# Re-staggering the software pipelines of the score pass and the node pass: stage order and lags on DVE, PE, Pool and ACT

A Trainium2 kernel in raw Bass, reviewed for correctness before it was run.

## The reference

~~~python
import numpy as np
import jax
import jax.numpy as jnp
def _softmax(x, axis=-1):
    return jax.nn.softmax(x, axis=axis)
def _gelu(x):
    return jax.nn.gelu(x, approximate=True)
def _silu(x):
    return jax.nn.silu(x)
def _sigmoid(x):
    return jax.nn.sigmoid(x)
def _layernorm(x, axis=-1, eps=1e-05):
    m = jnp.mean(x, axis=axis, keepdims=True)
    v = jnp.var(x, axis=axis, keepdims=True)
    return (x - m) / jnp.sqrt(v + eps)
def _scatter_add(tgt, idx, src, axis=0):
    return tgt.at[idx].add(src)
def _segment_sum(src, seg, n):
    return jax.ops.segment_sum(src, seg, n)
kernel_name = 'mk_gnn_preln_d2_gnn_r64_068601'
def setup_inputs(seed: int=0):
    np.random.seed(seed)
    _w = jnp.asarray
    def _rec_inputs():
        import jax
        import jax.numpy as jnp
        _gk = jax.random.key(seed)
        x = -0.000202 + 1 * jax.random.normal(jax.random.fold_in(_gk, 1), (100000, 128), jnp.float32)
        src = jax.random.randint(jax.random.fold_in(_gk, 2), (50000,), 0, 100000, jnp.int32)
        dst = jax.random.randint(jax.random.fold_in(_gk, 3), (50000,), 0, 100000, jnp.int32)
        _o = jnp.argsort(dst, stable=True)
        src = src[_o]
        dst = dst[_o]
        edge_type_64 = jax.random.randint(jax.random.fold_in(_gk, 13), (50000,), 0, 64, jnp.int32)
        return (x, src, dst, edge_type_64)
    x, src, dst, edge_type_64 = _rec_inputs()
    def _L0_gnn_setup():
        import jax, jax.numpy as jnp
        import numpy as np
        N_NODES = 50000
        N_EDGES = 12500
        C_IN = 128
        HID = 128
        C_OUT = 128
        def _glorot(key, shape):
            fan_in, fan_out = shape
            lim = (6.0 / (fan_in + fan_out)) ** 0.5
            return jax.random.uniform(key, shape, jnp.float32, -lim, lim)
        def _edge_conv(x, src, dst, W1, b1, W2, b2, n_nodes):
            xi = x[dst]
            xj = x[src]
            m = jnp.concatenate([xi, xj - xi], axis=-1)
            h = jax.nn.relu(m @ W1 + b1) @ W2 + b2
            agg = jax.ops.segment_max(h, dst, num_segments=n_nodes)
            return jnp.where(jnp.isfinite(agg), agg, 0.0)
        key = jax.random.key(seed)
        ks = jax.random.split(key, 8)
        x = jax.random.normal(ks[0], (N_NODES, C_IN), jnp.float32)
        edge_index = jax.random.randint(ks[1], (2, N_EDGES), 0, N_NODES, jnp.int32)
        return {'x': x, 'edge_index': edge_index, 'W1_in': _glorot(ks[2], (2 * C_IN, HID)), 'b1_in': jnp.zeros((HID,), jnp.float32), 'W2_in': _glorot(ks[3], (HID, HID)), 'b2_in': jnp.zeros((HID,), jnp.float32), 'W1_hid': _glorot(ks[4], (2 * HID, HID)), 'b1_hid': jnp.zeros((HID,), jnp.float32), 'W2_hid': _glorot(ks[5], (HID, HID)), 'b2_hid': jnp.zeros((HID,), jnp.float32), 'W1_out': _glorot(ks[6], (2 * HID, HID)), 'b1_out': jnp.zeros((HID,), jnp.float32), 'W2_out': _glorot(ks[7], (HID, C_OUT)), 'b2_out': jnp.zeros((C_OUT,), jnp.float32)}
    _L0_gnn_all = _L0_gnn_setup()
    _L0_gnn_in = {k: v for k, v in _L0_gnn_all.items() if k in ('W1_in', 'b1_in', 'W2_in', 'b2_in', 'W1_hid', 'b1_hid', 'W2_hid', 'b2_hid', 'W1_out', 'b1_out', 'W2_out', 'b2_out')}
    del _L0_gnn_all
    def _L1_gnn_setup():
        import jax, jax.numpy as jnp
        import numpy as np
        from jax import lax
        EMBED_DIM = 128
        N_RELATIONS = 64
        N_ENTITIES = 100000
        N_EDGES = 9375
        key = jax.random.key(seed)
        k1, k2, k3, k4, k5, k6 = jax.random.split(key, 6)
        entity_emb = jax.random.normal(k1, (N_ENTITIES, EMBED_DIM), dtype=jnp.float32)
        heads = jax.random.randint(k2, (N_EDGES,), 0, N_ENTITIES)
        rels = jax.random.randint(k3, (N_EDGES,), 0, N_RELATIONS)
        tails = jax.random.randint(k4, (N_EDGES,), 0, N_ENTITIES)
        rel_embed_weight = 0.01 * jax.random.normal(k5, (N_RELATIONS, EMBED_DIM), dtype=jnp.float32)
        xavier = float(np.sqrt(6.0 / (EMBED_DIM + EMBED_DIM)))
        W = jax.random.uniform(k6, (EMBED_DIM, EMBED_DIM), dtype=jnp.float32, minval=-xavier, maxval=xavier)
        return {'entity_emb': entity_emb, 'rel_embed_weight': rel_embed_weight, 'W': W, 'heads': heads, 'rels': rels, 'tails': tails}
    _L1_gnn_all = _L1_gnn_setup()
    _L1_gnn_in = {k: v for k, v in _L1_gnn_all.items() if k in ('rel_embed_weight', 'W')}
    del _L1_gnn_all
    return {'x': x, 'src': src, 'dst': dst, 'edge_type_64': edge_type_64, 'L0_gnn_W1_in': _L0_gnn_in['W1_in'], 'L0_gnn_b1_in': _L0_gnn_in['b1_in'], 'L0_gnn_W2_in': _L0_gnn_in['W2_in'], 'L0_gnn_b2_in': _L0_gnn_in['b2_in'], 'L0_gnn_W1_hid': _L0_gnn_in['W1_hid'], 'L0_gnn_b1_hid': _L0_gnn_in['b1_hid'], 'L0_gnn_W2_hid': _L0_gnn_in['W2_hid'], 'L0_gnn_b2_hid': _L0_gnn_in['b2_hid'], 'L0_gnn_W1_out': _L0_gnn_in['W1_out'], 'L0_gnn_b1_out': _L0_gnn_in['b1_out'], 'L0_gnn_W2_out': _L0_gnn_in['W2_out'], 'L0_gnn_b2_out': _L0_gnn_in['b2_out'], 'L1_gnn_rel_embed_weight': _L1_gnn_in['rel_embed_weight'], 'L1_gnn_W': _L1_gnn_in['W']}
def reference(x, src, dst, edge_type_64, L0_gnn_W1_in, L0_gnn_b1_in, L0_gnn_W2_in, L0_gnn_b2_in, L0_gnn_W1_hid, L0_gnn_b1_hid, L0_gnn_W2_hid, L0_gnn_b2_hid, L0_gnn_W1_out, L0_gnn_b1_out, L0_gnn_W2_out, L0_gnn_b2_out, L1_gnn_rel_embed_weight, L1_gnn_W):
    import jax
    import jax.numpy as jnp
    def _L0_gnn_ref(x, edge_index, W1_in, b1_in, W2_in, b2_in, W1_hid, b1_hid, W2_hid, b2_hid, W1_out, b1_out, W2_out, b2_out):
        import jax, jax.numpy as jnp
        import numpy as np
        N_NODES = 50000
        N_EDGES = 12500
        C_IN = 128
        HID = 128
        C_OUT = 128
        def _glorot(key, shape):
            fan_in, fan_out = shape
            lim = (6.0 / (fan_in + fan_out)) ** 0.5
            return jax.random.uniform(key, shape, jnp.float32, -lim, lim)
        def _edge_conv(x, src, dst, W1, b1, W2, b2, n_nodes):
            xi = x[dst]
            xj = x[src]
            m = jnp.concatenate([xi, xj - xi], axis=-1)
            h = jax.nn.relu(m @ W1 + b1) @ W2 + b2
            agg = jax.ops.segment_max(h, dst, num_segments=n_nodes)
            return jnp.where(jnp.isfinite(agg), agg, 0.0)
        src, dst = (edge_index[0], edge_index[1])
        n = x.shape[0]
        x = _edge_conv(x, src, dst, W1_in, b1_in, W2_in, b2_in, n)
        x = jax.nn.relu(x)
        x = _edge_conv(x, src, dst, W1_hid, b1_hid, W2_hid, b2_hid, n)
        x = jax.nn.relu(x)
        x = _edge_conv(x, src, dst, W1_out, b1_out, W2_out, b2_out, n)
        return x
    def _L1_gnn_ref(entity_emb, rel_embed_weight, W, heads, rels, tails):
        import jax, jax.numpy as jnp
        import numpy as np
        from jax import lax
        EMBED_DIM = 128
        N_RELATIONS = 64
        N_ENTITIES = 100000
        N_EDGES = 9375
        n_entities = entity_emb.shape[0]
        e_h = entity_emb[heads]
        e_t = entity_emb[tails]
        e_r = rel_embed_weight[rels]
        score = jnp.sum(e_t * jnp.tanh(e_h + e_r), axis=-1)
        score_exp = jnp.exp(score - lax.stop_gradient(jnp.max(score)))
        score_sum = jax.ops.segment_sum(score_exp, heads, num_segments=n_entities)
        attn = score_exp / (score_sum[heads] + 1e-10)
        agg = jax.ops.segment_sum(attn[:, None] * e_t, heads, num_segments=n_entities)
        out = (entity_emb + agg) @ W.T
        return jax.nn.leaky_relu(out, negative_slope=0.2)
    edge_index = jnp.stack([src, dst])
    h = jnp.maximum(_layernorm(x, axis=-1), 0.0)
    x = x + _L0_gnn_ref(h, edge_index, L0_gnn_W1_in, L0_gnn_b1_in, L0_gnn_W2_in, L0_gnn_b2_in, L0_gnn_W1_hid, L0_gnn_b1_hid, L0_gnn_W2_hid, L0_gnn_b2_hid, L0_gnn_W1_out, L0_gnn_b1_out, L0_gnn_W2_out, L0_gnn_b2_out)
    h = jnp.maximum(_layernorm(x, axis=-1), 0.0)
    x = x + _L1_gnn_ref(h, L1_gnn_rel_embed_weight, L1_gnn_W, src, edge_type_64, dst)
    return x
_drawn_inputs = setup_inputs
def setup_inputs(seed=0):
    import zlib
    import numpy as np
    out = dict(_drawn_inputs(seed))
    spreads = {'L0_gnn_b1_in': (0.0, 0.489),
     'L0_gnn_b2_in': (0.0, 0.372),
     'L0_gnn_b1_hid': (0.0, 0.315),
     'L0_gnn_b2_hid': (0.0, 0.1),
     'L0_gnn_b1_out': (0.0, 0.1),
     'L0_gnn_b2_out': (0.0, 0.1)}
    factors = {'L1_gnn_rel_embed_weight': 8.0}
    for name, (base, spread) in spreads.items():
        noise = np.random.default_rng([zlib.crc32(name.encode()), seed]).standard_normal(out[name].shape)
        drawn = base * np.exp(spread * noise) if base else spread * noise
        out[name] = jnp.asarray(drawn.astype(out[name].dtype))
    for name, factor in factors.items():
        out[name] = (out[name] * factor).astype(out[name].dtype)
    return out
~~~

## The kernel before

This version passed the check below.

Parts that the change does not touch are left out, as marked.

~~~python
import concourse.bass as bass
from concourse import mybir
from contextlib import ExitStack
F32 = mybir.dt.float32
I32 = mybir.dt.int32
ALU = mybir.AluOpType
ACT = mybir.ActivationFunctionType
AX = mybir.AxisListType
P = 128
TILES = 4
WIN = TILES * P
PIECE = 8
SUM_W = P + 4
SKIP = float(1 << 20)
HUGE = 3.0e38
EPS = 1e-5
RELATIONS = 64
def window(ap, w):
    return ap[bass.ds(w, 1)].rearrange("o p n -> (o p) n")
def hold(eng, go, sem, value):
    if not isinstance(value, int):
        value = eng.to_reg(value)
        eng.wait_ge(go, 1)
    eng.wait_ge(sem, value)
def later(i):
    return not isinstance(i, int) or i > 0
def in_steps(eng, count, unroll, *stages):
    deepest = max(lag for _, lag in stages)
    peeled = 1 + -(-deepest // unroll)
# ... lines 30 to 41 left out
def edge_conv_pass(nc, tag, consts, *, first, last, dst_row, table_in, x_rows, table_out, f_in, f_out,
# ... lines 43 to 47 left out
    with ctx:
        ctx.enter_context(nc.cleanup_on_exit())
        banks = consts["banks"]
        def sb(name, shape, dt=F32):
            return ctx.enter_context(nc.sbuf_tensor(f"{tag}_{name}", shape, dt))
        def sem(name):
            return nc.alloc_semaphore(f"{tag}_{name}")
# ... lines 55 to 114 left out
        def _(sp):
# ... lines 116 to 131 left out
            def store(i, s):
# ... lines 133 to 135 left out
                bulk(sp, n, bulk_done)
            in_steps(sp, windows, 2, (load, 0), (store, 4), *([(load_xd, 2)] if last else []))
            for s in (0, 1):
                sp.wait_ge(segmax_stored[s], 16 * rounds)
# ... lines 140 to 143 left out
        def _(pool):
# ... lines 145 to 157 left out
            def scatter(i, s):
# ... lines 159 to 161 left out
                for k in range(TILES):
                    pool.indirect_dma_start(
                        table_out[:, :], bass.IndirectOffsetOnAxis(ap=scatter_idx[s][:, k:k + 1], axis=0),
                        rows_out[s][:, k, :], None,
                        bounds_check=table_out.shape[0] - 1, oob_is_err=False).then_inc(scattered[s], 16)
            in_steps(pool, windows, 2, (gather, 0), (scatter, 3))
            for s in (0, 1):
                pool.wait_ge(scattered[s], 16 * TILES * rounds)
        @block.vector
        def _(dve):
            dve.wait_ge(weights_in, 5 * 16)
            nc.vector.tensor_tensor(wd[:, :], w1a[:, :], w1b[:, :], ALU.subtract).then_inc(wd_ready, 1)
            def next_indices(i, s):
                n = i * 2 + s
                if later(i):
# ... lines 177 to 181 left out
                ins.then_inc(gather_idx_ready, 1)
            def moments(i, s):
                n = i * 2 + s
                dve.wait_ge(gathered[s], 16 * gathers * (i + 1))
# ... lines 186 to 191 left out
                ins.then_inc(mean_var_ready, 1)
            def scale_and_shift(i, s):
                n = i * 2 + s
                dve.wait_ge(std_ready, n + 1)
                nc.vector.reciprocal(rstd[s][:, :], std[s][:, :]).then_inc(rstd_ready, 1)
                dve.wait_ge(rstd_ready, n + 1)
                nc.vector.scalar_tensor_tensor(shift[s][:, :], mean_var[s][:, :, 0], -1.0, rstd[s][:, :],
                                               ALU.mult, ALU.mult).then_inc(shift_ready, 1)
            def masks(i, s):
                n = i * 2 + s
                dve.wait_ge(drow_in[s], 16 * (i + 1))
                beside = drow[s][:, 2:] if backward else drow[s][:, :WIN]
                nc.vector.tensor_tensor(keep[s][:, :], drow[s][:, 1:WIN + 1], beside, ALU.is_equal).then_inc(keep_ready, 1)
                if last:
                    dve.wait_ge(keep_ready, n + 1)
                    nc.vector.tensor_scalar(penalty[s][:, :], keep[s][:, :], -1.0, HUGE, ALU.add, ALU.mult).then_inc(penalty_ready, 1)
            def spread(i, s):
                n = i * 2 + s
                dve.wait_ge(scan_in_loaded[s], 16 * (i + 1))
# ... lines 211 to 245 left out
            if first:
                in_steps(dve, windows, 2, (moments, 2), (maxima, 4), (scale_and_shift, 2), (rows, 4), (masks, 2),
                         (next_indices, 0))
            else:
                in_steps(dve, windows, 2, (maxima, 4), (rows, 4), (masks, 2), (spread, 2), (next_indices, 0))
        @block.scalar
        def _(act):
            act.wait_ge(weights_in, 5 * 16)
            def roots(i, s):
                n = i * 2 + s
                act.wait_ge(mean_var_ready, n + 1)
                nc.scalar.activation(std[s][:, :], mean_var[s][:, :, 1], ACT.Sqrt, bias=eps_col[:, :]).then_inc(std_ready, 1)
                act.dma_start(window(xd_stream, at(i, s)),
                              rows_in[s][:, TILES:, :].rearrange("p k f -> p (k f)")).then_inc(xd_stored[s], 16)
            def normalise(i, s):
                n = i * 2 + s
                act.wait_ge(shift_ready, n + 1)
# ... lines 263 to 289 left out
            if first:
                in_steps(act, windows, 2, (roots, 0), (layer2, 2), (layer1, 1), (normalise, 0), (move_x, 0))
            else:
                in_steps(act, windows, 2, (layer2, 2), (layer1, 1), (move_x, 0))
        @block.tensor
        def _(pe):
# ... lines 296 to 317 left out
            def layer2(i, s):
# ... lines 319 to 322 left out
                nc.tensor.matmul(ps_value[:, :], w2[:, :], hidden[s][:, :], start=True, stop=True).then_inc(value_summed, 1)
            def turn_maxima(i, s):
                n = i * 2 + s
                pe.wait_ge(segmax_ready, n + 1)
# ... lines 327 to 332 left out
            pe.wait_ge(wd_ready, 1)
            in_steps(pe, windows, 2, (layer2, 2), (layer1, 1), (turn_maxima, 2), (turn_x, 0))
def score_pass(nc, consts, *, dst_row, type_row, x1_table, f_in, xd_stream, et_stream, rel, scores, windows):
    ctx = ExitStack()
    with ctx:
        ctx.enter_context(nc.cleanup_on_exit())
        banks = consts["banks"]
        def sb(name, shape, dt=F32):
            return ctx.enter_context(nc.sbuf_tensor(f"sc_{name}", shape, dt))
        def sem(name):
            return nc.alloc_semaphore(f"sc_{name}")
        SIDES = 2 * TILES
# ... lines 345 to 355 left out
        U = 4
# ... lines 357 to 386 left out
        def _(sp):
# ... lines 388 to 408 left out
            def store(i, s):
                n, t, before, reused = names(i, s)
                hold(sp, go, normed_ready, n + 1)
                sp.dma_start(window(et_stream, at(i, s)),
                             normed[t][:, TILES:, :].rearrange("p k f -> p (k f)")).then_inc(et_stored[t], 16)
            in_steps(sp, windows, U, (load_destinations, 0), (load_maxima, 1), (load_xd, 2), (load_relations, 2), (store, 6))
            for t in (0, 1):
                sp.wait_ge(et_stored[t], 16 * (windows // 2))
        @block.gpsimd
        def _(pool):
            def gather(i, s):
# ... lines 420 to 423 left out
                for k in range(TILES):
                    pool.indirect_dma_start(
                        sides[s][:, k, :], None, x1_table[:, :],
                        bass.IndirectOffsetOnAxis(ap=gather_idx[t][:, k:k + 1], axis=0)).then_inc(gathered[t], 16)
            def roots(i, s):
                n, t, before, reused = names(i, s)
                hold(pool, go, var_ready, n + 1)
                nc.gpsimd.tensor_tensor(rstd[t][:, :], var_eps[t][:, :], consts["minus_half"][:, :], ALU.pow).then_inc(rstd_ready, 1)
            in_steps(pool, windows, U, (gather, 0), (roots, 2))
        @block.vector
        def _(dve):
            def next_indices(i, s):
                n, t, before, reused = names(i, s)
                if reused:
                    hold(dve, go, gathered[t], 16 * TILES * before)
                nc.vector.tensor_copy(gather_idx[t][:, :], consts["src_all"][:, bass.ds(at(i, s) * TILES, TILES)]).then_inc(gather_idx_ready, 1)
            def masks(i, s):
                n, t, before, reused = names(i, s)
                dve.wait_ge(drow_in[t], 16 * (before + 1))
                if reused:
                    dve.wait_ge(penalty_ready, n - 1)
                nc.vector.tensor_tensor(keep[t][:, :], drow[t][:, 1:WIN + 1], drow[t][:, 2:], ALU.is_equal).then_inc(keep_ready, 1)
            def relations(i, s):
                n, t, before, reused = names(i, s)
                dve.wait_ge(trow_in[t], 16 * (before + 1))
                if reused:
                    dve.wait_ge(arg_summed, n - 1)
                nc.vector.tensor_scalar(onehot[t][:, :], trow[t][:, :], relation_col[:, :], None, ALU.is_equal).then_inc(onehot_ready, 1)
            def spread(i, s):
                n, t, before, reused = names(i, s)
                dve.wait_ge(scan_in_loaded[t], 16 * (before + 1))
                dve.wait_ge(penalty_ready, n + 1)
                if reused:
                    dve.wait_ge(full_transposed, n - 1)
                if later(i) or s:
                    dve.wait_ge(full_ready, n)
                nc.vector.tensor_tensor_scan(full[t][:, ::-1], penalty[t][:, ::-1], scan_in[t][:, ::-1],
                                             full[1 - t][:, 0:1] if later(i) or s else 0.0,
                                             ALU.add, ALU.max).then_inc(full_ready, 1)
            def moments(i, s):
                n, t, before, reused = names(i, s)
                dve.wait_ge(full_transposed, n + 1)
                dve.wait_ge(xd_in[t], 16 * (before + 1))
                if later(i):
                    dve.wait_ge(normed_ready, n - (U - 1))
                nc.vector.tensor_tensor(sides[s][:, TILES:, :].rearrange("p k f -> p (k f)"), ps_full[t][:, :], xd[t][:, :],
                                        ALU.add).then_inc(xt_ready, 1)
                dve.wait_ge(gathered[t], 16 * TILES * (before + 1))
                for k in range(TILES):
                    nc.vector.bn_stats(stats[t][:, k, :], sides[s][:, k, :])
                dve.wait_ge(xt_ready, n + 1)
                for k in range(TILES, SIDES):
                    ins = nc.vector.bn_stats(stats[t][:, k, :], sides[s][:, k, :])
                ins.then_inc(stats_ready, 1)
                hold(dve, go, stats_ready, n + 1)
                for k in range(SIDES):
                    ins = nc.vector.bn_aggr(mean_var[t][:, k, :], stats[t][:, k, :])
                ins.then_inc(mean_var_ready, 1)
                dve.wait_ge(mean_var_ready, n + 1)
                if reused:
                    dve.wait_ge(rstd_ready, n - 1)
                nc.vector.tensor_scalar(var_eps[t][:, :], mean_var[t][:, :, 1], EPS, None, ALU.add).then_inc(var_ready, 1)
            def shifts(i, s):
                n, t, before, reused = names(i, s)
                dve.wait_ge(rstd_ready, n + 1)
                if reused:
                    dve.wait_ge(normed_ready, n - 1)
                nc.vector.scalar_tensor_tensor(shift[t][:, :], mean_var[t][:, :, 0], -1.0, rstd[t][:, :],
                                               ALU.mult, ALU.mult).then_inc(shift_ready, 1)
            def score(i, s):
                n, t, before, reused = names(i, s)
                dve.wait_ge(tanh_ready, n + 1)
                nc.vector.tensor_tensor(product[t][:, :, :].rearrange("p k f -> p (k f)"), tanh_sb[t][:, :],
                                        normed[t][:, TILES:, :].rearrange("p k f -> p (k f)"), ALU.mult).then_inc(product_ready, 1)
                hold(dve, go, product_ready, n + 1)
                nc.vector.tensor_reduce(scores[:, bass.ds(at(i, s) * TILES, TILES)], product[t][:, :, :], AX.X, ALU.add).then_inc(score_ready, 1)
            in_steps(dve, windows, U, (shifts, 5), (moments, 4), (masks, 2), (relations, 4), (spread, 3), (score, 6), (next_indices, 1))
        @block.scalar
        def _(act):
            def penalties(i, s):
                n, t, before, reused = names(i, s)
                act.wait_ge(keep_ready, n + 1)
                if reused:
                    act.wait_ge(full_ready, n - 1)
                nc.scalar.activation(penalty[t][:, :], keep[t][:, :], ACT.Identity, bias=consts["minus_huge"][:, :],
                                     scale=HUGE).then_inc(penalty_ready, 1)
            def normalise(i, s):
                n, t, before, reused = names(i, s)
                act.wait_ge(shift_ready, n + 1)
                if reused:
                    act.wait_ge(arg_summed, n - 1)
                    act.wait_ge(product_ready, n - 1)
                    act.wait_ge(et_stored[t], 16 * before)
                for k in range(SIDES):
                    ins = nc.scalar.activation(normed[t][:, k, :], sides[s][:, k, :], ACT.Relu,
                                               bias=shift[t][:, k:k + 1], scale=rstd[t][:, k:k + 1])
                ins.then_inc(normed_ready, 1)
            def tanhs(i, s):
                n, t, before, reused = names(i, s)
                act.wait_ge(arg_summed, n + 1)
                if reused:
                    act.wait_ge(product_ready, n - 1)
                nc.scalar.activation(tanh_sb[t][:, :], ps_arg[t][:, :], ACT.Tanh).then_inc(tanh_ready, 1)
            in_steps(act, windows, U, (tanhs, 4), (normalise, 3), (penalties, 0))
        @block.tensor
        def _(pe):
            def turn_maxima(i, s):
                n, t, before, reused = names(i, s)
                pe.wait_ge(full_ready, n + 1)
                if reused:
                    pe.wait_ge(xt_ready, n - 1)
                for k in range(TILES):
                    ins = nc.tensor.transpose(ps_full[t][:, k * P:(k + 1) * P], full[t][:, k * P:(k + 1) * P], ident[:, :])
                ins.then_inc(full_transposed, 1)
            def argument(i, s):
                n, t, before, reused = names(i, s)
                pe.wait_ge(normed_ready, n + 1)
                pe.wait_ge(onehot_ready, n + 1)
                if reused:
                    pe.wait_ge(tanh_ready, n - 1)
                nc.tensor.matmul(ps_arg[t][:, :], ident[:, :], normed[t][:, :TILES, :].rearrange("p k f -> p (k f)"),
                                 start=True, stop=False)
                for k in range(TILES):
                    ins = nc.tensor.matmul(ps_arg[t][:, k * P:(k + 1) * P], onehot[t][:, k * P:(k + 1) * P], rel_sb[:, :],
                                           start=False, stop=k == TILES - 1)
                ins.then_inc(arg_summed, 1)
            pe.wait_ge(rel_in, 16)
            in_steps(pe, windows, U, (argument, 2), (turn_maxima, 0))
def softmax_pass(nc, consts, *, scores, weights, edges_padded_from):
    ctx = ExitStack()
    with ctx:
        ctx.enter_context(nc.cleanup_on_exit())
        n = scores.shape[1]
        dst_sb = consts["dst_seg_all"]
        pad = ctx.enter_context(nc.sbuf_tensor("sm_pad", [P, n], F32))
        masked = ctx.enter_context(nc.sbuf_tensor("sm_masked", [P, n], F32))
        largest = ctx.enter_context(nc.sbuf_tensor("sm_largest", [P, 1], F32))
        largest_one = ctx.enter_context(nc.sbuf_tensor("sm_largest_one", [1, 1], F32))
        as_row, on_all = consts["banks"][0][0:1, :P], consts["banks"][1][:, 0:1]
        minus_largest = ctx.enter_context(nc.sbuf_tensor("sm_minus_largest", [P, 1], F32))
        masked_ready = nc.alloc_semaphore("sm_masked_ready")
        largest_ready = nc.alloc_semaphore("sm_largest_ready")
        row_ready = nc.alloc_semaphore("sm_row_ready")
        all_ready = nc.alloc_semaphore("sm_all_ready")
        minus_ready = nc.alloc_semaphore("sm_minus_ready")
        weights_ready = nc.alloc_semaphore("sm_weights_ready")
        go = consts["go"]
        block = ctx.enter_context(nc.Block())
        @block.vector
        def _(dve):
            nc.vector.tensor_scalar(pad[:, :], dst_sb[:, :], float(edges_padded_from), -HUGE, ALU.is_ge, ALU.mult).then_inc(masked_ready, 1)
            dve.wait_ge(masked_ready, 1)
            nc.vector.tensor_tensor(masked[:, :], scores[:, :], pad[:, :], ALU.add).then_inc(masked_ready, 1)
            dve.wait_ge(masked_ready, 2)
            nc.vector.tensor_reduce(largest[:, :], masked[:, :], AX.X, ALU.max).then_inc(largest_ready, 1)
            dve.wait_ge(row_ready, 1)
            nc.vector.tensor_reduce(largest_one[:, :], as_row[:, :], AX.X, ALU.max).then_inc(largest_ready, 1)
            dve.wait_ge(all_ready, 1)
            nc.vector.tensor_scalar(minus_largest[:, :], on_all[:, :], -1.0, None, ALU.mult).then_inc(minus_ready, 1)
        @block.tensor
        def _(pe):
            pe.wait_ge(largest_ready, 1)
            nc.tensor.transpose(as_row[:, :], largest[:, :], consts["ident"][:, :]).then_inc(row_ready, 1)
            pe.wait_ge(largest_ready, 2)
            nc.tensor.matmul(on_all[:, :], consts["ones"][0:1, 0, :P], largest_one[:, :], start=True, stop=True).then_inc(all_ready, 1)
        @block.scalar
        def _(act):
            act.wait_ge(minus_ready, 1)
            nc.scalar.activation(weights[:, :], masked[:, :], ACT.Exp, bias=minus_largest[:, :]).then_inc(weights_ready, 1)
def sum_pass(nc, consts, *, src_row, et_stream, sums_table, weights, windows):
    rounds = windows // 2
    ctx = ExitStack()
    with ctx:
        ctx.enter_context(nc.cleanup_on_exit())
        banks = consts["banks"]
        def sb(name, shape, dt=F32):
            return ctx.enter_context(nc.sbuf_tensor(f"sum_{name}", shape, dt))
        def sem(name):
            return nc.alloc_semaphore(f"sum_{name}")
        later_mask, spare_rows = consts["later_mask"], consts["spare_rows"]
        src_f = [sb(f"src_f{s}", [P, TILES]) for s in (0, 1)]
        srow = [sb(f"srow{s}", [P, WIN], I32) for s in (0, 1)]
        et = [sb(f"et{s}", [P, TILES, SUM_W]) for s in (0, 1)]
        wcol = [sb(f"wcol{s}", [P, TILES]) for s in (0, 1)]
        weighted = [sb(f"weighted{s}", [P, TILES, SUM_W]) for s in (0, 1)]
        equal = [sb(f"equal{s}", [P, TILES, WIN]) for s in (0, 1)]
        scrap = [sb(f"scrap{s}", [P, TILES, WIN], mybir.dt.bfloat16) for s in (0, 1)]
        n_later = [sb(f"n_later{s}", [P, TILES]) for s in (0, 1)]
        has_later = [sb(f"has_later{s}", [P, TILES]) for s in (0, 1)]
        to_spare = [sb(f"to_spare{s}", [P, TILES]) for s in (0, 1)]
# ... lines 614 to 731 left out
def node_pass(nc, consts, *, x1_table, sums_table, wt, out, nodes):
    rows = P * PIECE
    full_pieces = nodes // rows
    tail = (nodes - full_pieces * rows) // PIECE
    pieces = full_pieces + (1 if tail else 0)
    assert tail * PIECE == nodes - full_pieces * rows
    U = 6
    HALVES = PIECE // TILES
    ctx = ExitStack()
    with ctx:
        ctx.enter_context(nc.cleanup_on_exit())
        banks = consts["banks"]
        def sb(name, shape, slots):
            return [ctx.enter_context(nc.sbuf_tensor(f"n_{name}{s}", shape, F32)) for s in range(slots)]
        def sem(name):
            return nc.alloc_semaphore(f"n_{name}")
        ident, eps_col = consts["ident"], consts["eps"]
        wt_sb = sb("wt", [P, P], 1)[0]
        x1, sums = sb("x1", [P, PIECE, P], U), sb("sums", [P, PIECE, SUM_W], U)
        stats, mean_var = sb("stats", [P, PIECE, 6], 2), sb("mean_var", [P, PIECE, 2], 2)
        std, rstd, shift = sb("std", [P, PIECE], 2), sb("rstd", [P, PIECE], 2), sb("shift", [P, PIECE], 2)
        weight, rweight = sb("weight", [P, PIECE], 2), sb("rweight", [P, PIECE], 2)
        h, mean_agg, with_agg = sb("h", [P, PIECE, P], 2), sb("mean_agg", [P, PIECE, P], 2), sb("with_agg", [P, PIECE, P], 2)
        transposed, fifth = sb("transposed", [P, PIECE, P], 2), sb("fifth", [P, PIECE, P], 2)
        leaky, result = sb("leaky", [P, PIECE, P], 2), sb("result", [P, PIECE, P], 2)
        by_tile = [t[:, :].rearrange("p (k f) -> p k f", k=TILES) for t in banks]
        ps_t, ps_o = (by_tile[0:2], by_tile[2:4]), (by_tile[4:6], by_tile[6:8])
        wt_in = sem("wt_in")
        x1_in = [sem(f"x1_in{s}") for s in range(U)]
        sums_in = [sem(f"sums_in{s}") for s in range(U)]
        stored = [sem(f"stored{s}") for s in range(U)]
        stats_ready, mean_var_ready, std_ready, rstd_ready, shift_ready = (
            sem("stats_ready"), sem("mean_var_ready"), sem("std_ready"), sem("rstd_ready"), sem("shift_ready"))
        weight_ready, rweight_ready, h_ready = sem("weight_ready"), sem("rweight_ready"), sem("h_ready")
        mean_agg_ready, with_agg_ready = sem("mean_agg_ready"), sem("with_agg_ready")
        turned, transposed_ready, multiplied = sem("turned"), sem("transposed_ready"), sem("multiplied")
        fifth_ready, leaky_ready, result_ready = sem("fifth_ready"), sem("leaky_ready"), sem("result_ready")
        go = consts["go"]
        block = ctx.enter_context(nc.Block())
        def piece(table, n, parts):
            return table[bass.ds(n * rows, parts * PIECE), :].rearrange("(p j) f -> p j f", j=PIECE)
        def parts_of(i, s):
            return tail if tail and isinstance(i, int) and i * U + s == full_pieces else P
        def has_before(i, s):
            return later(i) or s > 1
        @block.sync
        def _(sp):
            sp.dma_start(wt_sb[:, :], wt).then_inc(wt_in, 16)
            def load(i, s):
                n, p = i * U + s, parts_of(i, s)
                if later(i):
                    hold(sp, go, result_ready, n - (U - 1))
                sp.dma_start(x1[s][:p, :, :], piece(x1_table, n, p)).then_inc(x1_in[s], 16)
                if later(i):
                    hold(sp, go, mean_agg_ready, n - (U - 1))
                sp.dma_start(sums[s][:p, :, :], piece(sums_table, n, p)).then_inc(sums_in[s], 16)
            def store(i, s):
                n, p = i * U + s, parts_of(i, s)
                hold(sp, go, result_ready, n + 1)
                sp.dma_start(piece(out, n, p), result[s % 2][:p, :, :]).then_inc(stored[s], 16)
            in_steps(sp, pieces, U, (store, 6), (load, 0))
            for s in range(U):
                sp.wait_ge(stored[s], 16 * (-(-(pieces - s) // U)))
        @block.gpsimd
        def _(pool):
            def finish(i, s):
                n, p = i * U + s, parts_of(i, s)
                pool.wait_ge(leaky_ready, n + 1)
                if has_before(i, s):
                    pool.wait_ge(stored[(s - 2) % U], 16 * (i + 1 if s > 1 else i))
                nc.gpsimd.tensor_tensor(result[s % 2][:p, :, :], leaky[s % 2][:p, :, :], x1[s][:p, :, :], ALU.add).then_inc(result_ready, 1)
            def means(i, s):
                n, p, t = i * U + s, parts_of(i, s), s % 2
                pool.wait_ge(rweight_ready, n + 1)
                if has_before(i, s):
                    pool.wait_ge(with_agg_ready, n - 1)
                nc.gpsimd.tensor_tensor(mean_agg[t][:p, :, :], sums[s][:p, :, :P],
                                        rweight[t][:p, :].unsqueeze(2).to_broadcast([p, PIECE, P]), ALU.mult).then_inc(mean_agg_ready, 1)
            in_steps(pool, pieces, U, (means, 0), (finish, 3))
        @block.vector
        def _(dve):
            def moments(i, s):
                n, p, t = i * U + s, parts_of(i, s), s % 2
                dve.wait_ge(x1_in[s], 16 * (i + 1))
                for k in range(PIECE):
                    ins = nc.vector.bn_stats(stats[t][:p, k, :], x1[s][:p, k, :])
                ins.then_inc(stats_ready, 1)
                dve.wait_ge(sums_in[s], 16 * (i + 1))
                nc.vector.tensor_scalar(weight[t][:p, :], sums[s][:p, :, P], 1e-10, None, ALU.add).then_inc(weight_ready, 1)
                hold(dve, go, stats_ready, n + 1)
                for k in range(PIECE):
                    ins = nc.vector.bn_aggr(mean_var[t][:p, k, :], stats[t][:p, k, :])
                ins.then_inc(mean_var_ready, 1)
                dve.wait_ge(weight_ready, n + 1)
                nc.vector.reciprocal(rweight[t][:p, :], weight[t][:p, :]).then_inc(rweight_ready, 1)
            def scale_and_shift(i, s):
                n, p, t = i * U + s, parts_of(i, s), s % 2
                dve.wait_ge(std_ready, n + 1)
                nc.vector.reciprocal(rstd[t][:p, :], std[t][:p, :]).then_inc(rstd_ready, 1)
                dve.wait_ge(rstd_ready, n + 1)
                nc.vector.scalar_tensor_tensor(shift[t][:p, :], mean_var[t][:p, :, 0], -1.0, rstd[t][:p, :],
                                               ALU.mult, ALU.mult).then_inc(shift_ready, 1)
            def attention(i, s):
                n, p, t = i * U + s, parts_of(i, s), s % 2
                dve.wait_ge(h_ready, n + 1)
                dve.wait_ge(mean_agg_ready, n + 1)
                if has_before(i, s):
                    dve.wait_ge(turned, n - 1)
                nc.vector.tensor_tensor(with_agg[t][:p, :, :], mean_agg[t][:p, :, :], h[t][:p, :, :], ALU.add).then_inc(with_agg_ready, 1)
            def leak(i, s):
                n, p, t = i * U + s, parts_of(i, s), s % 2
                dve.wait_ge(fifth_ready, n + 1)
                if has_before(i, s):
                    dve.wait_ge(result_ready, n - 1)
                for b in range(HALVES):
                    ins = nc.vector.tensor_tensor(leaky[t][:p, b * TILES:(b + 1) * TILES, :], ps_o[t][b][:p, :, :],
                                                  fifth[t][:p, b * TILES:(b + 1) * TILES, :], ALU.max)
                ins.then_inc(leaky_ready, 1)
            in_steps(dve, pieces, U, (attention, 2), (moments, 0), (leak, 3), (scale_and_shift, 0))
        @block.scalar
        def _(act):
            def roots(i, s):
                n, p, t = i * U + s, parts_of(i, s), s % 2
                act.wait_ge(mean_var_ready, n + 1)
                nc.scalar.activation(std[t][:p, :], mean_var[t][:p, :, 1], ACT.Sqrt, bias=eps_col[:p, :]).then_inc(std_ready, 1)
            def normalise(i, s):
                n, p, t = i * U + s, parts_of(i, s), s % 2
                act.wait_ge(shift_ready, n + 1)
                if has_before(i, s):
                    act.wait_ge(with_agg_ready, n - 1)
                for k in range(PIECE):
                    ins = nc.scalar.activation(h[t][:p, k, :], x1[s][:p, k, :], ACT.Relu,
                                               bias=shift[t][:p, k:k + 1], scale=rstd[t][:p, k:k + 1])
                ins.then_inc(h_ready, 1)
            def move_turned(i, s):
                n, p, t = i * U + s, parts_of(i, s), s % 2
                act.wait_ge(turned, n + 1)
                if has_before(i, s):
                    act.wait_ge(multiplied, n - 1)
                for b in range(HALVES):
                    ins = nc.scalar.copy(transposed[t][:, b * TILES:(b + 1) * TILES, :p], ps_t[t][b][:, :, :p])
                ins.then_inc(transposed_ready, 1)
            def fifths(i, s):
                n, p, t = i * U + s, parts_of(i, s), s % 2
                act.wait_ge(multiplied, n + 1)
                if has_before(i, s):
                    act.wait_ge(leaky_ready, n - 1)
                for b in range(HALVES):
                    ins = nc.scalar.mul(fifth[t][:p, b * TILES:(b + 1) * TILES, :], ps_o[t][b][:p, :, :], 0.2)
                ins.then_inc(fifth_ready, 1)
            in_steps(act, pieces, U, (roots, 0), (fifths, 3), (move_turned, 2), (normalise, 0))
        @block.tensor
        def _(pe):
            pe.wait_ge(wt_in, 16)
            def turn(i, s):
                n, p, t = i * U + s, parts_of(i, s), s % 2
                pe.wait_ge(with_agg_ready, n + 1)
                if has_before(i, s):
                    pe.wait_ge(transposed_ready, n - 1)
                for k in range(PIECE):
                    ins = nc.tensor.transpose(ps_t[t][k // TILES][:, k % TILES, :p], with_agg[t][:p, k, :], ident[:p, :p])
                ins.then_inc(turned, 1)
            def multiply(i, s):
                n, p, t = i * U + s, parts_of(i, s), s % 2
                pe.wait_ge(transposed_ready, n + 1)
                if has_before(i, s):
                    pe.wait_ge(leaky_ready, n - 1)
                for k in range(PIECE):
                    ins = nc.tensor.matmul(ps_o[t][k // TILES][:p, k % TILES, :], transposed[t][:, k, :p], wt_sb[:, :],
                                           start=True, stop=True)
                ins.then_inc(multiplied, 1)
            in_steps(pe, pieces, U, (multiply, 3), (turn, 2))
def build(nc, x, by_edge, dst_row, src_row, type_row, conv, rel, wt, out):
    nodes = x.shape[0]
    windows = dst_row.shape[0]
    edge_tiles = windows * TILES
    assert windows % 2 == 0
    table_rows = -(-(nodes + 1) // (P * PIECE)) * P * PIECE
    pieces = table_rows // (P * PIECE)
    assert pieces == windows
    node_piece = nodes // windows
    node_tail = nodes - node_piece * windows
    def dram(name, shape):
        return nc.dram_tensor(name, shape, F32, kind="Internal").ap()
    table2, table3, x1_table = (dram(n, (table_rows, P)) for n in ("table2", "table3", "x1_table"))
    sums_table = dram("sums_table", (table_rows + WIN, SUM_W))
    f1, f2, f3, xd_stream, et_stream = (dram(n, (windows, P, WIN)) for n in ("f1", "f2", "f3", "xd_stream", "et_stream"))
    ctx = ExitStack()
    with ctx:
        def sb(name, shape, dt=F32):
            return ctx.enter_context(nc.sbuf_tensor(name, shape, dt))
        zeros = sb("zeros", [P, PIECE * SUM_W])
        ones = sb("ones", [P, TILES, WIN])
        ident = sb("ident", [P, P])
        eps_col = sb("eps_col", [P, 1])
        later_mask = sb("later_mask", [P, TILES, WIN])
        spare_i, spare_rows = sb("spare_i", [P, TILES], I32), sb("spare_rows", [P, TILES])
        relation_i, relation_col = sb("relation_i", [RELATIONS, 1], I32), sb("relation_col", [RELATIONS, 1])
        scores = sb("scores", [P, windows * TILES])
        weights = sb("weights", [P, windows * TILES])
        src_all, dst_all, dst_seg_all, next_all, prev_all = (
            sb(n, [P, edge_tiles], I32) for n in ("src_all", "dst_all", "dst_seg_all", "next_all", "prev_all"))
        ends, firsts = sb("ends", [P, edge_tiles], I32), sb("firsts", [P, edge_tiles], I32)
        inner = [sb(f"inner{k}", [P, edge_tiles]) for k in (0, 1)]
        minus_half, minus_huge = sb("minus_half", [P, 2 * TILES]), sb("minus_huge", [P, 1])
        go = ctx.enter_context(nc.semaphore("set_up"))
        banks = [ctx.enter_context(nc.psum_tensor(f"bank{b}", [P, WIN], F32)) for b in range(8)]
        consts = {"banks": banks, "go": go, "ident": ident, "ones": ones, "eps": eps_col, "later_mask": later_mask, "spare_rows": spare_rows,
                  "relation_col": relation_col, "minus_half": minus_half,
                  "minus_huge": minus_huge, "src_all": src_all, "dst_all": dst_all, "dst_seg_all": dst_seg_all, "ends": ends,
                  "firsts": firsts}
        def clear(sp, table, n, width, sem):
            sp.dma_start(table[bass.ds(n * (P * PIECE), P * PIECE), :].rearrange("(p j) f -> p (j f)", j=PIECE),
                         zeros[:, :PIECE * width]).then_inc(sem, 16)
        with ExitStack() as setup:
            zeros_ready, memset_done = ctx.enter_context(nc.semaphore("zeros_ready")), ctx.enter_context(nc.semaphore("memset_done"))
            iota_done, cleared = ctx.enter_context(nc.semaphore("iota_done")), ctx.enter_context(nc.semaphore("cleared"))
            const_done = ctx.enter_context(nc.semaphore("const_done"))
            by_edge_in, inner_ready = ctx.enter_context(nc.semaphore("by_edge_in")), ctx.enter_context(nc.semaphore("inner_ready"))
# ... lines 951 to 976 left out
            def _(sp):
                for k, t in enumerate((src_all, dst_all, dst_seg_all, next_all, prev_all)):
                    sp.dma_start(t[:, :], by_edge[k]).then_inc(by_edge_in, 16)
                sp.wait_ge(zeros_ready, 1)
                with sp.Fori(0, pieces) as n:
                    clear(sp, table2, n, P, cleared)
                sp.dma_start(x1_table[nodes - node_tail:nodes, :], x[nodes - node_tail:nodes, :]).then_inc(cleared, 16)
# ... lines 984 to 986 left out
                sp.dma_start(sums_table[table_rows:, :].rearrange("(p j) f -> p (j f)", j=TILES), zeros[:, :TILES * SUM_W]).then_inc(cleared, 16)
                sp.wait_ge(cleared, 16 * (pieces + 3))
        def copy_x(sp, n, sem):
            size = node_piece * P // 16
# ... lines 991 to 1003 left out
def kernel(x, src, dst, edge_type_64, **p):
# ... lines 1005 to 1034 left out
    ap = {n: nc.dram_tensor(n, a.shape, mybir.dt.from_np(a.dtype), kind="ExternalInput").ap() for n, a in arrays.items()}
    out = nc.dram_tensor("out", x.shape, F32, kind="ExternalOutput").ap()
# ... lines 1037 to 1040 left out
~~~

## The change

The change retunes how the stages of the score pass and the node pass are staggered, so that engines wait less on work just issued. In the score pass DVE runs `score` one step later and ahead of `spread` and `moments`, and PE runs `argument` one step later. In the node pass `normalise` and `scale_and_shift` move to lag 1, and `leak` and `finish` to lag 4. No instruction, buffer or semaphore wait is edited; only the arguments of `in_steps` change.

~~~diff
--- before.py
+++ after.py
@@ -496,9 +496,9 @@
                 nc.vector.tensor_tensor(product[t][:, :, :].rearrange("p k f -> p (k f)"), tanh_sb[t][:, :],
                                         normed[t][:, TILES:, :].rearrange("p k f -> p (k f)"), ALU.mult).then_inc(product_ready, 1)
                 hold(dve, go, product_ready, n + 1)
                 nc.vector.tensor_reduce(scores[:, bass.ds(at(i, s) * TILES, TILES)], product[t][:, :, :], AX.X, ALU.add).then_inc(score_ready, 1)
-            in_steps(dve, windows, U, (shifts, 5), (moments, 4), (masks, 2), (relations, 4), (spread, 3), (score, 6), (next_indices, 1))
+            in_steps(dve, windows, U, (shifts, 5), (score, 7), (spread, 3), (moments, 4), (masks, 2), (relations, 4), (next_indices, 1))
         @block.scalar
         def _(act):
             def penalties(i, s):
                 n, t, before, reused = names(i, s)
@@ -547,9 +547,9 @@
                     ins = nc.tensor.matmul(ps_arg[t][:, k * P:(k + 1) * P], onehot[t][:, k * P:(k + 1) * P], rel_sb[:, :],
                                            start=False, stop=k == TILES - 1)
                 ins.then_inc(arg_summed, 1)
             pe.wait_ge(rel_in, 16)
-            in_steps(pe, windows, U, (argument, 2), (turn_maxima, 0))
+            in_steps(pe, windows, U, (argument, 3), (turn_maxima, 0))
 def softmax_pass(nc, consts, *, scores, weights, edges_padded_from):
     ctx = ExitStack()
     with ctx:
         ctx.enter_context(nc.cleanup_on_exit())
@@ -806,9 +806,9 @@
                 if has_before(i, s):
                     pool.wait_ge(with_agg_ready, n - 1)
                 nc.gpsimd.tensor_tensor(mean_agg[t][:p, :, :], sums[s][:p, :, :P],
                                         rweight[t][:p, :].unsqueeze(2).to_broadcast([p, PIECE, P]), ALU.mult).then_inc(mean_agg_ready, 1)
-            in_steps(pool, pieces, U, (means, 0), (finish, 3))
+            in_steps(pool, pieces, U, (finish, 4), (means, 0))
         @block.vector
         def _(dve):
             def moments(i, s):
                 n, p, t = i * U + s, parts_of(i, s), s % 2
@@ -846,9 +846,9 @@
                 for b in range(HALVES):
                     ins = nc.vector.tensor_tensor(leaky[t][:p, b * TILES:(b + 1) * TILES, :], ps_o[t][b][:p, :, :],
                                                   fifth[t][:p, b * TILES:(b + 1) * TILES, :], ALU.max)
                 ins.then_inc(leaky_ready, 1)
-            in_steps(dve, pieces, U, (attention, 2), (moments, 0), (leak, 3), (scale_and_shift, 0))
+            in_steps(dve, pieces, U, (scale_and_shift, 1), (attention, 2), (leak, 4), (moments, 0))
         @block.scalar
         def _(act):
             def roots(i, s):
                 n, p, t = i * U + s, parts_of(i, s), s % 2
@@ -878,9 +878,9 @@
                     act.wait_ge(leaky_ready, n - 1)
                 for b in range(HALVES):
                     ins = nc.scalar.mul(fifth[t][:p, b * TILES:(b + 1) * TILES, :], ps_o[t][b][:p, :, :], 0.2)
                 ins.then_inc(fifth_ready, 1)
-            in_steps(act, pieces, U, (roots, 0), (fifths, 3), (move_turned, 2), (normalise, 0))
+            in_steps(act, pieces, U, (normalise, 1), (roots, 0), (fifths, 3), (move_turned, 2))
         @block.tensor
         def _(pe):
             pe.wait_ge(wt_in, 16)
             def turn(i, s):
~~~

## The check

The check is the build for the chip, then a run in the instruction-level simulator with its race detector on. The run must end, and the outputs must be finite and agree with the reference within bounds. The ways it can end:

A. it passes
B. a data race: two accesses to the same memory (SBUF, PSUM or DRAM) that nothing orders, a PSUM bank conflict among them
C. a semaphore race: a wait that different increments can meet, or an increment or clear that is not ordered with a wait and can change what the wait sees
D. deadlock or hang: instructions wait on each other for ever, whether the build finds the cycle, the simulator stops, or the run times out
E. NaN or inf turns up in an output or on the way
F. wrong values: finite, but they differ from the reference by more than the check allows
G. a read of memory that was never written or still holds another tile's data, or an access out of bounds
H. the build refuses the kernel: no space, an operand or instruction that the hardware rules do not allow, or a check of the builder such as low-precision accumulation
I. the chip stops the program with an error

## The review, before the run

Only stage order and lags move. The risk is therefore a wait that was left out because the old order implied it, or a cycle between engines. There are 98 windows and 98 pieces. Below, X(n) is stage X on window n.

**Deadlock, score pass.** DVE step m runs shifts(m-5), score(m-7), spread(m-3), moments(m-4), masks(m-2), relations(m-4), next_indices(m-1).
- spread(m-3) needs penalties(m-3), which follows normalise(m-6) on ACT. That needs shifts(m-6) and score(m-8), both at DVE step m-1, and store(m-8).
- score(m-7) needs tanhs(m-7) and so argument(m-7), at PE step m-4, behind turn_maxima(m-5).
- relations(m-4) needs argument(m-6), whose normalise(m-6) is fed at DVE step m-1.
- Every dependency points to earlier work, so there is no cycle.

**Deadlock, node pass.** attention(m-2) needs normalise(m-2), fed by scale_and_shift(m-2) at DVE step m-1. leak(m-4) needs fifths(m-4) at ACT step m-1 and finish(m-6) at Pool step m-2. load(n) needs finish(n-6), at Pool step n-2. No cycle.

**Peeling.** Lag 7 with unroll 4 peels three rounds, so the loop's first window is at least 5. Lag 4 with unroll 6 peels two. Both suit `later` and `has_before`.

**Node-pass reuse.**
- `rstd`, `shift`: scale_and_shift(n) waits `std_ready`; roots(n) follows normalise(n-1) on ACT. Safe.
- `mean_var`, `std`: scale_and_shift(n-1) precedes moments(n) on DVE. Safe.
- `rweight`: attention(n-2), which waits `mean_agg_ready`, precedes moments(n). Safe.
- `h`, `mean_agg`, `with_agg`, `transposed`, `fifth`, `leaky`, `result`, `x1`, `sums` and the PSUM banks have explicit waits.

**Score-pass reuse with explicit waits.** `keep` (`penalty_ready`), `penalty` (`full_ready`), `full` (`full_transposed`), `ps_full` (`xt_ready`), `ps_arg` (`tanh_ready`), `onehot` (`arg_summed`), `normed`, `tanh_sb`, `shift`, `var_eps` and `gather_idx` all hold.

**The doubtful buffer: `rstd[t]` in the score pass.** It has two slots. Pool's `roots` writes it after one wait only, `hold(pool, go, var_ready, n + 1)`. ACT's normalise(n-2) reads the same slot through `scale=rstd[t][:, k:k + 1]`. Nothing in `roots` waits on `normed_ready`, so at the last window the order must come through moments(n).

- Old order: moments(n) waits `full_transposed` n+1. turn_maxima(n) followed argument(n-2) on PE, and argument(n-2) waits `normed_ready` n-1. This covered every window.
- New order: argument has lag 3, so turn_maxima(n) follows only argument(n-3), which proves normalise(n-3).
- A replacement exists in the body. spread(n+1) now precedes moments(n) on DVE and waits `penalty_ready` n+2; penalties(n+1) follows normalise(n-2) on ACT.
- That replacement needs window n+1. For n = 97 there is no spread(98).

Before moments(97), DVE has these facts:
- shifts(96): `normed_ready` 95, so normalise(94).
- score(94): `tanh_ready` 95, so tanhs(94), which ACT runs just before normalise(95).
- spread(97): penalties(97), behind normalise(94).
- `full_transposed` 98: argument(94), so normalise(94).
- The wait inside moments: `normed_ready` 94.

The loads and gathers prove no later normalise. relations(97) would prove normalise(95) through `arg_summed` 96, but it comes after moments(97).

So roots(97) writes `rstd[1]` with nothing ordering it after normalise(95)'s reads. normalise(95) and moments(97) are both released by about the time of tanhs(94), so they can run side by side. Values may survive, but a detector that follows semaphore order should report the pair.

Least trust: `roots` in the score pass, at the last window. A wait there on `normed_ready` n-1 when reused would close it. The inference assumes that the unseen tail of `in_steps` skips windows past the count.

**Numerics, shapes, space.** No operand or arithmetic changes.

A 0.26, B 0.65, C 0.02, D 0.04, E 0.005, F 0.01, G 0.01, H 0.003, I 0.002

Forecast: B

## The result

The version failed with a data race.

~~~text
RaceCondition: Single-core race (core 0)
WRITE(sc_rstd1) without proper synchronization with prior op READ(sc_rstd1) which is Activation instruction #2914, but this WRITE is only synchronized with Activation instructions through #2913.
Prior Instruction I-4924 : ACT Activation wait:S[sc_et_stored1]>=752 out=[dt.float32@sc_normed1_set:[[1024, 128], [1, 128]]] in=[dt.float32@sc_sides3_set:[[1024, 128], [1, 128]], dt.float32@sc_shift1_set:[[8, 128], [1, 1]], dt.float32@sc_rstd1_set:[[8, 128], [1, 1]], 0] func=ActivationFunctionType.Relu 
Current Instruction I-3701 :  PL TensorTensor wait:S[sc_var_ready]>=98 out=[dt.float32@sc_rstd1_set:[[8, 128], [1, 8]]] in=[dt.float32@sc_var_eps1_set:[[8, 128], [1, 8]], dt.float32@minus_half_set:[[8, 128], [1, 8]]] op=AluOpType.pow  update:S[sc_rstd_ready]++1
~~~

## The repair

A later version passed the same check. Against the failing version:

~~~diff
--- before.py
+++ after.py
@@ -422,18 +422,20 @@
                 if later(i):
                     hold(pool, go, normed_ready, n - (U - 1))
                 for k in range(TILES):
                     pool.indirect_dma_start(
                         sides[s][:, k, :], None, x1_table[:, :],
                         bass.IndirectOffsetOnAxis(ap=gather_idx[t][:, k:k + 1], axis=0)).then_inc(gathered[t], 16)
             def roots(i, s):
                 n, t, before, reused = names(i, s)
                 hold(pool, go, var_ready, n + 1)
+                if reused:
+                    hold(pool, go, normed_ready, n - 1)
                 nc.gpsimd.tensor_tensor(rstd[t][:, :], var_eps[t][:, :], consts["minus_half"][:, :], ALU.pow).then_inc(rstd_ready, 1)
             in_steps(pool, windows, U, (gather, 0), (roots, 2))
         @block.vector
         def _(dve):
             def next_indices(i, s):
                 n, t, before, reused = names(i, s)
                 if reused:
                     hold(dve, go, gathered[t], 16 * TILES * before)
                 nc.vector.tensor_copy(gather_idx[t][:, :], consts["src_all"][:, bass.ds(at(i, s) * TILES, TILES)]).then_inc(gather_idx_ready, 1)
~~~

## Why

**The fault.** Two slots of `rstd` serve all windows of the score pass. Pool's `roots` writes `rstd[t]`, and ACT's `normalise` reads it as `scale=rstd[t][:, k:k + 1]`. In the failing version `roots(n)` waits for one thing, `hold(pool, go, var_ready, n + 1)`. Nothing there says that `normalise(n-2)`, the last reader of the slot, has finished. For `roots(97)` that order had to arrive indirectly, through what DVE had waited for before `moments(97)` raised `var_ready`.

**The report, counted out.**
- There are 98 windows, since 100001 rows in pieces of 1024 round up to 98. The last is n = 97.
- The write waits `sc_var_ready` >= 98, which is n + 1 for n = 97, so it is `roots(97)` into slot 1.
- The read waits `sc_et_stored1` >= 752 = 16 × 47. With input `sc_sides3`, that fits window 95 = 23 × 4 + 3, so it is `normalise(95)`.
- That wait is the last one in front of the eight activations, so the reported read is the first of the eight.

**Why the old order held.** On PE, `(argument, 2), (turn_maxima, 0)` put `argument(95)` in front of `turn_maxima(97)`. `argument(95)` waits `normed_ready` 96, which `normalise(95)` raises with its last activation. `moments(97)` waits `full_transposed` 98, so the proof travelled from PE to DVE and on to Pool.

**What broke it.** `(argument, 3)` puts only `argument(94)` in front of `turn_maxima(97)`, which proves `normalise(94)`. The new DVE order gives a partial substitute. `spread(n+1)` now stands before `moments(n)` and waits `penalty_ready` n + 2. On ACT, `penalties(n+1)` follows `normalise(n-2)`. For n = 97 there is no window 98, so the substitute is missing.

The furthest ACT point that DVE knows before `moments(97)` is `tanhs(94)`, through `score(94)`. ACT runs `normalise(95)` directly after it. The message agrees: the write is ordered through #2913, and the read is #2914, one further on.

**The repair.** `if reused:` with `hold(pool, go, normed_ready, n - 1)` makes `roots(97)` wait for 96 increments, which are windows 0 to 95. The increment sits on the last of the eight activations, so all reads of the slot are over. This is a real ordering of the write after its readers in every window where `reused` holds (by its use elsewhere, from the third on), so it cures the fault. It adds no cycle: `normalise(n-2)` needs `roots(n-2)`, never `roots(n)`. The later version passed.

The repair changes nothing else. The new DVE order, `(argument, 3)` and all the node-pass lags stay as they were, so those lines need no repair of their own for this check. Putting `argument` back at lag 2 should also restore the old chain; that is not run.

**Not settled.** `names` and most of the body of `in_steps` are left out. The reading of `before` as 47 for window 95 and the skipping of windows past the count are inferred, though both fit the message. The report names one pair; that the earlier windows were ordered rests on the code.

## On a chip

It could do harm: the overview page of the Trainium skill says engines run independently and that unsynchronised access to shared memory is a real hazard. By the code, if the earlier store awaited through `et_stored` is late, `normalise(95)` can still be waiting while `roots(97)` overwrites `rstd[1]`, and window 95 would then be scaled by window 97's values and get wrong scores. No chip run is shown, so how often the timing would allow it is open.

## The review in hindsight

The forecast was right, and so was the place: `rstd[1]`, `roots(97)` against `normalise(95)`.

The step that decided it was asking what `roots` itself waits for, finding only `var_ready`, and listing the facts DVE holds before `moments(97)`. The best of them was "`tanh_ready` 95, so tanhs(94), which ACT runs just before normalise(95)". The tool says the same with #2913 and #2914. Checking the substitute order through `spread(n+1)` at the last window, instead of accepting it from the steady body, was what separated a pass from a race. The remedy it named, a wait in `roots` on `normed_ready` n-1 when reused, is the repair.

One gap: the score pass's `stats`, `mean_var`, `product`, `sides` and `xd` were not traced, although `moments` and `score` moved. The later version left their code alone and passed.

## What to carry to other kernels

When a change moves stage lags or order, look first for buffers whose writer has no wait on its last reader, because their order can hang on the stage order of other engines. For each, rebuild the chain of waits under the new order, and do it separately for the last windows: a chain through window n+1 does not exist for the final one. A direct wait by the writer on the reader's semaphore, raised on the reader's last instruction, does not rest on such a chain; check its count, that it covers each reader of the slot, and that it closes no cycle under the new lags.
